# A change to a kernel

A Trainium2 kernel in raw Bass. Each change is traced through the code before it is run; then its result is given, and at the end why.

## The inputs

From the reference program:

~~~python
kernel_name = 'mk_macaron_d2_jaxref_r8_7416b0'
~~~

The reference program's inputs, by name, type and shape:

~~~text
L0_attn_x: float32 [4, 1024, 128]
L0_attn_Wq: float32 [128, 128]
L0_attn_bq: float32 [128]
L0_attn_Wk: float32 [128, 128]
L0_attn_bk: float32 [128]
L0_attn_Wv: float32 [128, 128]
L0_attn_bv: float32 [128]
L0_attn_Wo: float32 [128, 128]
L0_attn_bo: float32 [128]
L0_attn_projection: float32 [16, 32, 8]
L0_ffn_expert_sel: float32 [32, 128]
L0_ffn_keys: float32 [32, 128, 64]
L0_ffn_values: float32 [32, 64, 128]
L1_attn_P_q: float32 [16, 128, 64]
L1_attn_P_k: float32 [16, 128, 64]
L1_attn_P_v: float32 [16, 128, 64]
L1_attn_P_o: float32 [16, 128, 64]
L1_ffn_Wg: float32 [128, 8]
L1_ffn_W1: float32 [8, 128, 512]
L1_ffn_b1: float32 [8, 512]
L1_ffn_W2: float32 [8, 512, 128]
L1_ffn_b2: float32 [8, 128]
~~~

## The kernel

This version passes the check below. Parts that the changes do not touch are left out, as marked.

~~~python
from contextlib import ExitStack
from dataclasses import dataclass
from typing import Callable
import concourse.bass as bass
from concourse import mybir
F32 = mybir.dt.float32
F32R = mybir.dt.float32r
BF16 = mybir.dt.bfloat16
I32 = mybir.dt.int32
U32 = mybir.dt.uint32
ALU = mybir.AluOpType
ACT = mybir.ActivationFunctionType
AX = mybir.AxisListType
P = 128
BATCH, SEQ = 4, 1024
T = BATCH * SEQ
NT = T // P
BT = 4
BLK = BT * P
# ... lines 20 to 26 left out
KVW = HPC * HD0
# ... lines 28 to 34 left out
QT = SEQ // P
LOGIT_SCALE = 8.0
MASKED = 1e38
# ... lines 38 to 73 left out
def build(nc, I, out):
    top = ExitStack()
    def sb(name, shape, dt, stack=top):
        return stack.enter_context(nc.sbuf_tensor(name, shape, dt))
# ... lines 78 to 82 left out
        held.append(nc.alloc_semaphore(name))
        return held[-1]
    x = sb("x", [P, NT, P], F32)
    xh = sb("xh", [P, T], F32R)
    xl = sb("xl", [P, T], F32R)
    w32_mem = ExitStack()
    w32 = sb("w32", [P, 4, 2048], F32, w32_mem)
    w32_mem.close()
    wreg = sb("wreg", [P, 4, 2048], F32R)
    r = sb("r", [P, 2, BLK], F32)
    hg = sb("hg", [P, 2, BLK], F32)
    raw_mem = ExitStack()
    raw_all = sb("raw_all", [P, 4, H1 * DK], F32, raw_mem)
    raw_q, raw_k, raw_v, raw_o = (raw_all[:, k, :] for k in range(4))
    raw_mem.close()
    raw_flat = raw_all[:].rearrange("p a n -> p (a n)")
    HID = 5
    hidden = raw_flat[:, 0:HID * BLK].rearrange("p (s n) -> p s n", n=BLK)
    row_even = raw_flat[:, 4 * H1 * DK - 2 * BT * ROW:].rearrange("p (t c w) -> p t c w", t=BT, c=2)
    hh = sb("hh", [P, SLOTS, BLK], F32R)
    hl = sb("hl", [P, SLOTS, BLK], F32R)
    later_mem = ExitStack()
    later = sb("later", [P, T], F32, later_mem)
    later_mem.close()
    spare_sets_room = sb("spare_sets_room", [P, T], F32R)
    gate = sb("gate", [P, NT, 32], F32)
# ... lines 109 to 115 stand in the diff
    wg_centred = sb("wg_centred", [P, E1], F32)
    ln_eps = sb("ln_eps", [P, 1], F32)
    b1c = sb("b1c", [P, NF1], F32)
    b2c = sb("b2c", [P, E1], F32)
    kept_nb, kept_rs = sb("kept_nb", [P, NT], F32), sb("kept_rs", [P, NT], F32)
    weight2 = sb("weight2", [P, 2, NT], F32)
    answer = sb("answer", [P, 2, NT], I32)
    expert_of = sb("expert_of", [P, SPARSE + 2], I32)
    blank = sb("blank", [P, ROW], F32)
    row = sb("row", [P, BT, 2, ROW], F32)
    b1_now, b2_now = sb("b1_now", [P, 2, F1 // P], F32), sb("b2_now", [P, 2], F32)
    answer_to = sb("answer_to", [P, 2, BT], I32)
    rows = nc.dram_tensor("rows", [ROWS, ROW], F32, kind="Internal").ap()
    answers = nc.dram_tensor("answers", [2 * T, P], F32, kind="Internal").ap()
    st = sb("st", [P, BT, 6], F32)
    mv = sb("mv", [P, BT, 2], F32)
    var, rs, rt = (sb(n, [P, BT], F32) for n in ("var", "rs", "rt"))
    ed = sb("ed", [P, 2, BT, P], F32)
    xn = ed[:, 0]
    oT = ed[:, 1].rearrange("p t d -> p (t d)")
    psum = top.enter_context(nc.psum_tensor("psum", [P, 8, BLK], F32))
    def bank(k):
        return psum[:, k, :]
    def tiles(k):
        return psum[:, k, :].rearrange("p (t d) -> p t d", t=BT)
    def blk(i, n=BLK):
        return bass.ds(i * n, n)
    def spread_gates(pe, dst, i):
        for t in range(BT):
            one = gate[:, bass.ds(i * BT + t, 1), :].rearrange("p a e -> p (a e)")
            for c in range(P // E0):
                last = pe.matmul(dst[c * E0:(c + 1) * E0, t * P:(t + 1) * P], one, ident[:], start=True, stop=True)
# ... lines 148 to 197 left out
    def deviations(dve, then, some=slice(0, NT)):
# ... lines 199 to 222 left out
    def split_pe(pe, S, beside=None):
        for i in range(NB):
# ... lines 225 to 227 left out
            for t in range(BT):
                last = pe.transpose(tiles(i % 2)[:, t, :], ed[:, i % 2, t, :], ident[:])
# ... lines 230 to 280 left out
    def setup():
# ... lines 282 to 289 left out
        S = {n: sem("op_" + n) for n in names}
# ... lines 291 to 293 left out
        B_X, B_L, B_P, B_M, B_W, B_V = (0, 1), (2, 3), 4, 5, 6, 7
# ... lines 295 to 313 left out
            sp.dma_start(rawB1[:], I["L1_ffn_b1"].rearrange("e (q p) -> (e q) p", p=P)).then_inc(w_load, 16)
            sp.dma_start(rawB2[:], I["L1_ffn_b2"]).then_inc(w_load, 16)
            for k, n in enumerate("qkv"):
                sp.dma_start(rawA[:, k, :], I["L0_attn_W" + n]).then_inc(w_load, 16)
                sp.dma_start(bcol[:, k:k + 1], I["L0_attn_b" + n].rearrange("(p a) -> p a", a=1)).then_inc(w_load, 16)
            for k, n in enumerate("kv"):
                sp.dma_start(kv_bias[:, k * P:(k + 1) * P], I["L0_attn_b" + n].rearrange("(a p) -> a p", a=1).to_broadcast([P, P])
                             ).then_inc(w_load, 16)
            sp.dma_start(wo0[:], I["L0_attn_Wo"]).then_inc(w_load, 16)
            sp.dma_start(bo_all[:], I["L0_attn_bo"].rearrange("(a p) -> a p", a=1).to_broadcast([P, P])).then_inc(w_load, 16)
        def gpsimd(pool):
            n = 0
            def then(ins):
                nonlocal n
                n += 1
                ins.then_inc(fixed, 1)
                pool.wait_ge(fixed, n)
            def select(m, pattern, base, cm, op, fill):
                then(pool.affine_select(out=m, in_=m, compare_op=op, fill=fill, base=base,
                                        pattern=pattern, channel_multiplier=cm))
            then(pool.memset(ident[:], 0.0))
            select(ident[:], [[-1, P]], 0, 1, ALU.not_equal, 1.0)
            pool.memset(mean_of[:], 1.0 / P)
            pool.memset(ln_eps[:], LN_EPS)
            pool.memset(spare_p[:], 0.0).then_inc(consts, 1)
            then(pool.memset(before[:], 1.0))
# ... lines 340 to 346 stand in the diff
            select(pair_ones[:, H1 + 1:H1 + 2], [[0, 1]], -DK, 1, ALU.is_ge, 0.0)
            pool.iota(iota[:], [[1, 32]], base=0, channel_multiplier=0,
                      allow_small_or_imprecise_dtypes=True)
            pool.iota(iota8[:], [[1, E1]], base=-E1, channel_multiplier=0,
                      allow_small_or_imprecise_dtypes=True)
            pool.iota(answer[:], [[T, 2], [P, NT]], base=0, channel_multiplier=1)
            then(pool.memset(blank[:], 0.0))
            pool.memset(blank[:, P:], NOWHERE)
            then(pool.memset(headones[:], 1.0))
            v = headones[:].rearrange("p (g d) -> p g d", d=HD0)
            select(v, [[-HD0, H0], [0, HD0]], 0, 1, ALU.is_ge, 0.0)
            select(v, [[HD0, H0], [0, HD0]], HD0 - 1, -1, ALU.is_ge, 0.0)
            then(pool.memset(m32[:], 1.0))
            v = m32[:].rearrange("p (g d) -> p g d", d=HD0)
            select(v, [[-FEAT0, HPC], [0, HD0]], 0, 1, ALU.is_ge, 0.0)
            select(v, [[FEAT0, HPC], [0, HD0]], FEAT0 - 1, -1, ALU.is_ge, 0.0)
            then(pool.memset(ones32[:], 1.0))
            pool.wait_ge(p_load, 16)
            for c in range(NCH):
                then(pool.tensor_copy(bigP[:, c], rawP[:, c:c + 1, :].to_broadcast([P, H0, HD0])))
                select(bigP[:, c], [[-FEAT0, H0], [0, HD0]], FEAT0 * HPC * c, 1, ALU.is_ge, 0.0)
                select(bigP[:, c], [[FEAT0, H0], [0, HD0]], FEAT0 - 1 - FEAT0 * HPC * c, -1, ALU.is_ge, 0.0)
            pool.tensor_copy(iota[0:1, 0:1], iota[0:1, 0:1]).then_inc(consts, 1)
            def low(i):
                pool.wait_ge(S["xT_out"], i + 1)
                pool.wait_ge(S["xh_done"], i + 1)
                pool.tensor_tensor(xl[:, blk(i)], xT[:, blk(i)], xh[:, blk(i)].bitcast(F32), ALU.subtract)
            def rest_of(k, part, parts):
                hi, lo, w = weights[k]
                pool.wait_ge(cast, k + 1)
                step = w.shape[1] // parts
# ... lines 378 to 390 left out
        def tensor(pe):
            def turn(i):
                pe.wait_ge(S["xn_ready"], i + 1)
                wait_past(pe, S["xh_done"], i - 1)
                for t in range(BT):
                    last = pe.transpose(tiles(B_X[i % 2])[:, t, :], ed[:, i % 2, t, :], ident[:])
# ... lines 397 to 404 left out
            def small_ones():
# ... lines 406 to 408 left out
                for c in range(NCH):
                    last = pe.transpose(tiles(B_P)[:, c, :], bigP[:, c].rearrange("p h d -> p (h d)"), ident[:])
                last.then_inc(wp_done, 1)
                for k, n in enumerate((1, 0)):
                    last = pe.transpose(bank(B_W)[:, k * P:(k + 1) * P], rawA[:, n, :], ident[:])
                last.then_inc(wp_done, 1)
                pe.transpose(bank(B_M)[:, 0:NF1], rawB1[:], ident[0:NF1, 0:NF1])
                pe.transpose(bank(B_M)[:, NF1:NF1 + E1], rawB2[:], ident[0:E1, 0:E1])
# ... lines 417 to 430 left out
            pe.transpose(bank(B_P)[:, 0:E0], rawS[:], ident[0:E0, 0:E0]).then_inc(s_turned, 1)
# ... lines 432 to 442 left out
        def scalar(act):
# ... lines 444 to 460 left out
            def round_weights(k, load, count):
                hi, lo, w = weights[k]
                act.wait_ge(load, 16 * count)
# ... lines 464 to 472 left out
            def fold(k):
                act.wait_ge(folded, k + 1)
                if k < 2:
                    src = bank((B_V, B_W)[k])
                    act.activation(raw_fold[:, k, :], src, ACT.Copy).then_inc(fold_raw, 1)
                    act.activation((wkp, wqp)[k][:, 0], src, ACT.Copy).then_inc(fold_out, 1)
                elif k == 2:
                    act.activation(neg_bp[:], bank(B_P), ACT.Copy, scale=-1.0)
                    for c in range(NCH):
                        mine = slice(c * KVW, (c + 1) * KVW)
                        act.activation(bp_rows[mine, :], bank(B_P)[mine, c * P:(c + 1) * P], ACT.Copy)
                        act.activation(mask4[mine, :], headones[mine, :].rearrange("p (h d) -> p h d", d=HD0)
# ... lines 485 to 515 left out
            def then(ins):
                nonlocal n
                n += 1
                ins.then_inc(S["step"], 1)
                dve.wait_ge(S["step"], n)
# ... lines 521 to 554 left out
    def wait_past(e, semaphore, count):
        if not isinstance(count, int) or count > 0:
            e.wait_ge(semaphore, count)
# ... lines 558 to 561 left out
    def choose_gates(dve, k, S, gtok, left, parts=(0, 1, 2)):
# ... lines 563 to 577 left out
            dve.tensor_tensor(gate[:, blk(k, BT), :], gtok[:, :, 0:E0], left[:, :, 0:E0], ALU.subtract).then_inc(S["gate_set"], 1)
# ... lines 579 to 597 left out
    adj, both, sums, s1, s2 = (later[:, 8 * N + a:8 * N + a + w] for a, w in ((0, 2 * E1), (16, 2 * E1), (32, 2 * NT), (96, NT),
                                                                             (128, NT)))
# ... lines 600 to 603 left out
    def choose_step(dve, i, k, S, found):
# ... lines 605 to 617 left out
        def wide(v):
            return v[:].unsqueeze(2).to_broadcast([P, BT, E1])
        raw = found[:, RAW_AT:RAW_AT + BT * E1].rearrange("p (t e) -> p t e", t=BT)
        below = L[:, four, :]
        back8 = iota8[:].unsqueeze(1).to_broadcast([P, BT, E1])
        m1, m2 = (m16[:, c * E1:(c + 1) * E1, four].rearrange("p e t -> p t e") for c in range(2))
        before_e, behind_e = (run[:].rearrange("p (e k) -> p e k", e=E1 + 1)[:, a:a + E1, 0] for a in range(2))
        if k == 0:
            last = dve.tensor_reduce(most[:], raw, AX.X, ALU.max)
        elif k == 1:
            last = dve.tensor_tensor(below, raw, wide(most), ALU.subtract)
        elif k == 2:
            last = dve.scalar_tensor_tensor(eq[:], below, 0.0, back8, ALU.is_equal, ALU.mult)
        elif k in (3, 9):
            last = dve.tensor_reduce(top_at[:], eq[:], AX.X, ALU.min)
        elif k in (4, 10):
            last = dve.tensor_tensor(m1 if k == 4 else m2, back8, wide(top_at), ALU.is_equal)
        elif k == 5:
            last = dve.scalar_tensor_tensor(rest[:], m1, -3e38, below, ALU.mult, ALU.add)
        elif k == 6:
            last = dve.tensor_reduce(most[:], rest[:], AX.X, ALU.max)
        elif k == 7:
            last = dve.tensor_tensor(eq[:], rest[:], wide(most), ALU.is_equal)
# ... lines 641 to 650 left out
        elif k == 14:
            last = dve.tensor_tensor(place[:], place[:], shift[:].unsqueeze(2).to_broadcast([P, E1, 2 * BT]), ALU.add)
# ... lines 653 to 655 left out
        elif k == 16:
            last = dve.tensor_reduce(row_sum[:], place[:].rearrange("p e (c t) -> p c t e", c=2), AX.X, ALU.add)
# ... lines 658 to 671 left out
        at = i * BT + t
        last = act.activation(row_of(i)[:, t, :, 0:P], x[:, at:at + 1, :].to_broadcast([P, 2, P]), ACT.Identity,
                              bias=kept_nb[:, at:at + 1], scale=kept_rs[:, at:at + 1])
        last.then_inc(S["filled"], 1)
    def tag_rows(dve, i, S):
        wait_sent(dve, S, i)
        dve.tensor_copy(row_of(i)[:, :, :, P:].bitcast(I32), answer[:, :, blk(i, BT)].rearrange("p c t -> p t c").unsqueeze(3)
# ... lines 679 to 696 left out
    def experts(dve, S):
        n = 0
        def then(ins):
            nonlocal n
            n += 1
            ins.then_inc(S["end_step"], 1)
            dve.wait_ge(S["end_step"], n)
# ... lines 704 to 710 left out
        then(dve.tensor_tensor(near, shifted.unsqueeze(2).to_broadcast([P, 32, E1]),
                               last_of.unsqueeze(1).to_broadcast([P, 32, E1]), ALU.is_ge))
        then(dve.tensor_reduce(found, near, AX.X, ALU.add))
        then(dve.tensor_tensor(near, near, blocks.unsqueeze(1).to_broadcast([P, 32, E1]), ALU.mult))
        then(dve.tensor_reduce(first_of, near, AX.X, ALU.add))
# ... lines 716 to 724 left out
        def then(ins):
            nonlocal n
            n += 1
            ins.then_inc(S["pos_step"], 1)
            dve.wait_ge(S["pos_step"], n)
# ... lines 730 to 737 left out
    def answer_weights(dve, S):
        n = 0
        def then(ins):
            nonlocal n
            n += 1
            ins.then_inc(S["weight_step"], 1)
            dve.wait_ge(S["weight_step"], n)
        def wide(v):
            return v.unsqueeze(2).to_broadcast([P, NT, E1])
        M1, M2 = (m16[:, k * E1:(k + 1) * E1, :].rearrange("p e t -> p t e") for k in range(2))
        then(dve.tensor_tensor(pos2, pos2, adj[:].unsqueeze(2).to_broadcast([P, 2 * E1, NT]), ALU.add))
        then(dve.tensor_reduce(s1, G, AX.X, ALU.add))
        then(dve.reciprocal(s2, s1))
        then(dve.tensor_tensor(G, G, wide(s2), ALU.mult))
        then(dve.tensor_tensor(A, M1, M2, ALU.add))
        then(dve.tensor_tensor(A, A, G, ALU.mult))
        then(dve.tensor_reduce(s1, A, AX.X, ALU.add))
        then(dve.tensor_scalar(s1, s1, GATE_EPS, None, ALU.add))
        then(dve.reciprocal(s2, s1))
        then(dve.tensor_tensor(G, G, wide(s2), ALU.mult))
# ... lines 758 to 760 left out
        then(dve.tensor_reduce(sums, tmp.rearrange("p c e t -> p c t e"), AX.X, ALU.add))
        dve.tensor_scalar(weight2[:], sums, 0.5, None, ALU.mult).then_inc(S["weighted"], 1)
    def blank_rows(sp, blanked):
        with sp.Fori(0, ROWS // BLK) as k:
            sp.dma_start(rows[blk(k), :].rearrange("(t p) w -> p t w", p=P),
                         blank[:].unsqueeze(1).to_broadcast([P, BT, ROW])).then_inc(blanked, 16)
        sp.wait_ge(blanked, 16 * (ROWS // BLK))
    PAIRS = H1 // 2
# ... lines 769 to 781 left out
    def heads_pe(pe, H):
        pe.wait_ge(H["o_dealt"], 1)
        for k in range(2):
            for q in range(BT):
                last = pe.transpose(tiles(B_O[k])[:, q, :], dealt_o[:, (k * BT + q) * P:(k * BT + q + 1) * P], ident[:])
# ... lines 787 to 831 left out
    def gated(ph, ahead, choose_late, nf, up, dn, scale):
        names = ["up_done", "g_done", "g_copied", "hg_done", "hi_done", "lo_dve", "lo_pool", "dn_done", "oT_ready",
                 "back_done", "added", "xn_ready", "xT_done", "xh_done", "xl_done", "step", "blanked"]
        S = {n: sem(f"{ph}_{n}") for n in names}
# ... lines 836 to 864 left out
        def next_xT(pe, i):
            pe.wait_ge(S["xn_ready"], i + 1)
            wait_past(pe, S["xl_done"], i)
            for t in range(BT):
                last = pe.transpose(tiles(B_XT)[:, t, :], xn[:, t, :], ident[:])
# ... lines 870 to 898 left out
        def tensor(pe):
# ... lines 900 to 927 left out
            def back(i, first):
# ... lines 929 to 931 left out
                for t in range(BT):
                    last = pe.transpose(tiles(B_BACK)[:, t, :], oT[:, t * P:(t + 1) * P], ident[:])
# ... lines 934 to 1033 left out
    def sort_sems(ph, first):
        names = ("up_done", "g_done", "g_copied", "hid_done", "dn_done", "oT_ready", "back_done", "added", "step", "root", "scaled",
                 "xT_done", "xT_copied", "logit_done", "r_init", "pick_step", "place_step", "counted", "filled", "tagged", "spaced", "all_counted",
                 "end_step", "logits_scaled", "pos_step", "listed", "sorted", "exp_done")
        if first:
            names += ("routed", "gate_in", "cleared", "max_done", "top_set", "rest_set", "gate_set")
        S = {n: sem(f"{ph}_{n}") for n in names}
        S["sent"] = [sem(f"{ph}_sent{a}") for a in range(2)]
        return S
    def first_gates(S):
# ... lines 1044 to 1049 left out
        def squash(act, src):
            act.wait_ge(S["routed"], 1)
            act.activation(gtok[:, :, 0:E0], src[:, 0:P].rearrange("p (t e) -> p t e", t=BT), ACT.Sigmoid).then_inc(S["gate_in"], 1)
# ... lines 1053 to 1059 left out
        def copy(act, src):
            act.wait_ge(S["g_done"], 1)
            act.activation(hg[:, 1, :], src, ACT.Copy).then_inc(S["g_copied"], 1)
        return Gates(S, route, squash, choose, spread, copy)
    def sorted_ffn(S, nf, up, dn, relu, scale, first=False, ahead=None, closing=None, weights=None, used=()):
# ... lines 1065 to 1092 left out
        def tensor(pe):
# ... lines 1094 to 1122 left out
            def back(k):
# ... lines 1124 to 1127 left out
                for t in range(BT):
                    last = pe.transpose(tiles(B_TURN)[:, t, :], oT[:, t * P:(t + 1) * P], ident[:])
                last.then_inc(S["back_done"], 1)
            def turn_x(k):
                pe.wait_ge(S["added"], k + 1)
                for t in range(BT):
                    last = pe.transpose(tiles(B_TURN)[:, t, :], x[:, k * BT + t, :], ident[:])
# ... lines 1135 to 1143 left out
            def count(k):
# ... lines 1145 to 1150 left out
            for i in range(PERIODS):
                for j in range(nf):
# ... lines 1153 to 1164 left out
                    for k in last_apart(i, j, COUNT, LAST_COUNT):
                        count(k)
# ... lines 1167 to 1177 left out
        def scalar(act):
# ... lines 1179 to 1225 left out
            act.activation(G, L, ACT.Exp).then_inc(S["exp_done"], 1)
        def vector(dve):
# ... lines 1228 to 1280 left out
            dve.tensor_tensor(L, L, kept_rs[:].unsqueeze(2).to_broadcast([P, NT, E1]), ALU.mult).then_inc(S["logits_scaled"], 1)
            positions(dve, S)
        def gpsimd(pool):
# ... lines 1284 to 1289 left out
            for k in range(NB):
# ... lines 1291 to 1293 left out
                if k == 0:
                    for one in used:
                        pool.sem_clear(one)
# ... lines 1297 to 1306 left out
    UNROLL = SEQ // BLK
# ... lines 1308 to 1349 left out
    def linear_kv(ahead, late):
        names = ("kv_done", "f_done", "biased", "squared", "reduced", "rooted", "n_set", "inv", "spread", "scaled", "f_ready", "cleared",
                 "sums_done", "fin_step", "y_ready", "turned", "kept", "summed", "ks_read", "w_load")
        S = {n: sem(f"a0_{n}") for n in names}
# ... lines 1354 to 1366 left out
        def turn(pe, b):
            pe.wait_ge(S["y_ready"], b + 1)
            wait_past(pe, S["ks_read"], b)
            for k in range(2):
                last = pe.transpose(bank(B_T)[:, k * P:(k + 1) * P], y_sums[:, k * P:(k + 1) * P], ident[:])
# ... lines 1372 to 1377 left out
        def tensor(pe):
# ... lines 1379 to 1383 left out
            def keys_values(i):
                wait_past(pe, S["biased"], 2 * i)
                pe.wait_ge(ahead["xl_done"], i + 1)
                for t in range(BT):
                    half = t % 2 * 2 * P
                    token_major(bank(B_KV[t // 2])[:, half:half + 2 * P], KVT, i * BT + t).then_inc(S["kv_done"], 1)
# ... lines 1390 to 1393 left out
            def sums(i):
# ... lines 1395 to 1403 left out
                for t in range(BT):
                    for k in range(2):
                        for c in range(NCH):
                            if k == 0:
                                mine = v_scaled[:, i % 2, t * P + c * KVW:t * P + (c + 1) * KVW]
                            else:
                                mine = k_inv[i % 2][:, t, c, :]
                            last = pe.matmul(bank(B_X[b % 2])[c * KVW:(c + 1) * KVW, k * KVN:(k + 1) * KVN], mine,
                                             feat_k[i % 2][:, t, c, :], start=(u == 0 and t == 0 and k == 0),
                                             stop=(u == UNROLL - 1 and t == BT - 1), skip_group_check=True)
# ... lines 1414 to 1438 left out
        def gpsimd(pool):
# ... lines 1440 to 1443 left out
            for i in range(NB):
# ... lines 1445 to 1449 left out
                pool.tensor_tensor(xb, xb, bo_all[:].unsqueeze(1).to_broadcast([P, BT, P]), ALU.add)
        def scalar(act):
            for i in range(NB):
# ... lines 1453 to 1460 left out
                act.activation(k_inv[i % 2].rearrange("p t c (h d) -> p (t c h) d", d=HD0),
                               rn[:].unsqueeze(2).to_broadcast([P, BT * H0, HD0]), ACT.Copy).then_inc(S["spread"], 1)
                if i == 1:
                    late.scalar(act)
        def keep(dve, b):
            dve.wait_ge(S["turned"], b + 1)
            dve.tensor_tensor(kvbd[:, b].rearrange("p k (c w) -> p (k c) w", c=NCH),
                              bank(B_T)[:, 0:2 * P].rearrange("p (g w) -> p g w", w=KVW),
                              m32[:].unsqueeze(1).to_broadcast([P, 2 * NCH, KVW]), ALU.mult).then_inc(S["kept"], 1)
# ... lines 1470 to 1484 left out
        def vector(dve):
            def bias(i, a):
# ... lines 1487 to 1489 left out
                dve.tensor_tensor(kv_raw[:, :, 2 * a:2 * a + 2, :], bank(B_KV[a]).rearrange("p (t k n) -> p k t n", t=2, k=2),
                                  kv_bias[:].rearrange("p (k n) -> p k n", k=2).unsqueeze(2).to_broadcast([P, 2, 2, P]), ALU.add
# ... lines 1492 to 1498 left out
            def norms(i, n):
                if n == 0:
                    dve.wait_ge(S["squared"], i + 1)
                    wait_past(dve, S["rooted"], i)
                    dve.tensor_reduce(k_sum[:], k_sq.rearrange("p (g d) -> p g d", d=HD0), AX.X, ALU.add
# ... lines 1504 to 1513 left out
            def then(ins):
                nonlocal n
                n += 1
                ins.then_inc(S["fin_step"], 1)
                dve.wait_ge(S["fin_step"], n)
            def finish(b):
# ... lines 1520 to 1524 left out
                then(dve.tensor_reduce(v_sum[:], own_four[:], AX.X, ALU.add))
# ... lines 1526 to 1530 left out
                dve.tensor_scalar(y_sums[:, P:], y_sums[:, P:], YAT_EPS * SEQ, None, ALU.add).then_inc(S["y_ready"], 1)
# ... lines 1532 to 1575 left out
    def linear_q(ahead, end_pe, end_dve, gates):
        names = ("q_done", "squared", "nn_done", "rooted", "n_set", "s_done", "relu_done", "num_done", "den_done", "num_set", "den_step",
                 "den_set", "d_turned", "inv", "wide", "w_turned", "o_ready", "y_done", "added", "step", "root", "scaled", "xn_ready",
                 "xT_done", "xT_out", "xl_done")
        S = {n: sem(f"a0q_{n}") for n in names}
# ... lines 1581 to 1584 left out
        def turn_wide(pe, i):
            pe.wait_ge(S["wide"], i + 1)
            for t in range(BT):
                last = pe.transpose(tiles(B_T)[:, t, :], r_wide[:, t * P:(t + 1) * P], ident[:])
# ... lines 1589 to 1597 left out
        def next_xT(pe, i):
            pe.wait_ge(S["xn_ready"], BT * (i + 1))
            wait_past(pe, S["xT_out"], i)
            for t in range(BT):
                last = pe.transpose(tiles(B_XT)[:, t, :], xn[:, t, :], ident[:])
            last.then_inc(S["xT_done"], 1)
        def tensor(pe):
# ... lines 1605 to 1615 left out
            def attend(i, k):
# ... lines 1617 to 1621 left out
                for c in range(NCH):
                    mine = slice(c * KVW, (c + 1) * KVW)
                    last = pe.matmul(bank((B_NUM, B_DEN)[k])[mine, :], kvbd[:, i // UNROLL, k, mine], feat_q[i % 2][:, c, :],
                                     start=True, stop=True)
                last.then_inc(S["den_done" if k else "num_done"], 1)
            def turn_den(i):
# ... lines 1628 to 1633 left out
                for t in range(BT):
                    last = pe.transpose(tiles(B_T)[:, t, :], q_den[:, t * P:(t + 1) * P], ident[:])
# ... lines 1636 to 1672 left out
        def widen(act, i):
            act.wait_ge(S["inv"], i + 1)
            wait_past(act, S["w_turned"], i)
            act.activation(r_wide.rearrange("p (g d) -> p g d", d=HD0), rn[:].unsqueeze(2).to_broadcast([P, BT * H0, HD0]),
                           ACT.Copy).then_inc(S["wide"], 1)
# ... lines 1678 to 1746 left out
        def inverse(dve, i):
            dve.wait_ge(S["d_turned"], i + 1)
            wait_past(dve, S["wide"], i)
# ... lines 1750 to 1841 left out
        S = {n: sem(f"{ph}_{n}") for n in names}
# ... lines 1843 to 1845 left out
    def moe_experts(S, before):
# ... lines 1847 to 1857 left out
        class Block:
            def __init__(self, g, c, loop):
                self.g, self.c, self.loop = g, c, loop
                self.n, self.odd, self.half = 2 * g + c, c % 2, g + c // 2
# ... lines 1862 to 1867 left out
        def iterations(e, one):
            for c in (-1, 0, 1):
                one(Block(0, c, False))
            with e.Fori(1, (SPARSE - 1) // 2) as g:
                for a in range(2):
                    one(Block(g, a, True))
            for c in range(SPARSE - 1, SPARSE + 2):
                one(Block(0, c, False))
        def sync(sp):
# ... lines 1877 to 1879 left out
            def one(b):
# ... lines 1881 to 1885 left out
                if back.there():
                    if back.past(2):
                        sp.wait_ge(y_sent[back.odd], 16 * BT * back.half)
                    sp.dma_start(answer_to[:, back.odd, :].unsqueeze(2), rows_from(sp, back)[:, :, P:].bitcast(I32),
# ... lines 1890 to 1893 left out
            iterations(sp, one)
        def tensor(pe):
            def turn(b):
                pe.wait_ge(x_load[b.odd], 16 * (b.half + 1))
                if b.past(1):
                    pe.wait_ge(S["xl_done"], b.n)
                for t in range(BT):
                    last = pe.transpose(tiles(B_XT)[:, t, :], x_in[:, b.odd, t, :], ident[:])
# ... lines 1902 to 1925 left out
            def back(b):
# ... lines 1927 to 1929 left out
                for t in range(BT):
                    last = pe.transpose(tiles(B_BACK)[:, t, :], yT[:, t * P:(t + 1) * P], ident[:])
                last.then_inc(S["back_done"], 1)
            def one(b):
# ... lines 1934 to 1943 left out
            iterations(pe, one)
        def scalar(act):
# ... lines 1946 to 1972 left out
            def one(b):
# ... lines 1974 to 1985 left out
            iterations(act, one)
        def vector(dve):
# ... lines 1988 to 2018 left out
            def leave(b):
                dve.wait_ge(S["back_done"], b.n + 1)
                if b.past(2):
                    dve.wait_ge(y_sent[b.odd], 16 * BT * b.half)
                dve.tensor_copy(y_row[:, b.odd], tiles(B_BACK)).then_inc(S["y_out"], 1)
            def one(b):
# ... lines 2025 to 2053 left out
            iterations(dve, one)
            dve.wait_ge(before["exp_done"], 1)
            answer_weights(dve, S)
        def gpsimd(pool):
            def one(b):
                out = b + -2
                if out.there():
                    pool.wait_ge(S["y_out"], out.n + 1)
                    pool.wait_ge(to_load[out.odd], 16 * (out.half + 1))
# ... lines 2063 to 2072 left out
            for c in range(SPARSE + 2):
                one(Block(0, c, False))
        return Stage(S, tensor, scalar, vector, gpsimd, sync)
    def moe_combine(before, S, beside=None):
# ... lines 2077 to 2238 left out
        def tensor(pe):
            if final:
                return
            for i in range(NB):
                if i == 2 * PAIR + 1:
                    beside.next(pe)
                if i in by_act:
                    pe.wait_ge(S["xn_act"], by_act.index(i) + 1)
                else:
                    pe.wait_ge(S["xn_dve"], by_dve.index(i) + 1)
                if i == 2 * PAIR:
                    beside.out(pe)
                for t in range(BT):
                    last = pe.transpose(tiles(B_XT[i])[:, t, :], normal[:, i * BT + t, :], ident[:])
# ... lines 2253 to 2256 left out
    def softmax_diagonal(split, used):
        names = ("projected", "out_act", "out_dve", "k_hi", "k_lo", "q_hi", "q_lo", "multiplied", "scored", "mx_done", "diag_in",
                 "exp_done", "own_turned", "arg_set", "all_exp", "inverted", "p_set", "p_kept", "blanked")
        S = {n: sem(f"a1_{n}") for n in names}
        sets = [w[:].rearrange("p s n -> p (s n)")[:, k * SEQ:(k + 1) * SEQ] for w in (hh, hl) for k in range(2)]
        spare_sets = [spare_sets_room[:, k * SEQ:(k + 1) * SEQ] for k in range(4)]
        KH, KL, QH, QL = zip(sets, spare_sets)
        KF = (r[:].rearrange("p s n -> p (s n)"), row[:].rearrange("p s c w -> p (s c w)")[:, 0:SEQ])
# ... lines 2265 to 2267 left out
        arg, esum = gate[:, :, 0:H1], gate[:, :, H1:]
        PER = BATCH
        UNITS = PAIRS * PER
        BANKS = 8
        PROJECT = (("q", 1), ("k", 1), ("k", 0), ("q", 0))
        NP = len(PROJECT)
        ORDER = (1, 5, 6, 4, 2, 3, 7)
        LITTLE = {1: (1,), 2: (2, 0), 3: (3,)}
        DIAG, QUARTERS = 1, 4
# ... lines 2277 to 2281 left out
            return NP + u * PER_UNIT
        def project_bank(v, k):
            return (k if v == 0 else before_unit(v - 1) + k) % BANKS
        def first_bank(u, n):
            at = before_unit(u) + (NP if u < UNITS - 1 else 0) + sum(BANKS_OF[:n])
            return at % BANKS
        def scored_before(u, n, a):
            return u * NS + 2 * n + a
        def wide(q):
            return (q + 1) * P
        def big_scores(u, n, a):
            k = first_bank(u, n) + 2 * a
            return psum[:, k % BANKS:k % BANKS + 2, 0:wide(ORDER[n]) // 2]
        def small_scores(u, n, q, a):
            at = 3 * P if q == 0 else 0
            return psum[:, (first_bank(u, n) + a) % BANKS, at:at + wide(q)]
        def kept_at(w, u, q, a):
            g, b = which(u)
            return w[:, b * QT + q:b * QT + q + 1, 2 * g + a:2 * g + a + 1].rearrange("p t a -> p (t a)")
        def spare_of(u, a):
            return psum[:, (first_bank(u, ORDER.index(DIAG)) + a) % BANKS, 2 * P:]
        def which(u):
            return u % PAIRS, u // PAIRS
        def turned_own(src):
            return src.rearrange("p (k c e) -> p c k e", k=2, c=QUARTERS)[:, :, :, 0:H1]
        last_user = {}
# ... lines 2308 to 2320 stand in the diff
            e.wait_ge(S["projected"], v * NP + k + 1)
            wait_past(e, S["multiplied"], v - 1 if kind == "k" else v)
        def gpsimd(pool):
            def split(v):
                s = v % 2
                wait_out(pool, v, "k")
                if v >= 2:
                    pool.wait_ge(S["scored"], (v - 1) * NS)
                pool.tensor_copy(KH[s], KF[s]).then_inc(S["k_hi"], 1)
                pool.wait_ge(S["k_hi"], v + 1)
                pool.tensor_tensor(KL[s], KF[s], KH[s].bitcast(F32), ALU.subtract).then_inc(S["k_lo"], 1)
                wait_out(pool, v, "q")
                pool.tensor_copy(QH[s], QF).then_inc(S["q_hi"], 1)
                pool.wait_ge(S["q_hi"], v + 1)
                pool.tensor_tensor(QL[s], QF, QH[s].bitcast(F32), ALU.subtract).then_inc(S["q_lo"], 1)
                wait_past(pool, S["scored"], v and scored_before(v - 1, ORDER.index(DIAG), 1) + 1)
                pool.tensor_tensor(prod, QF, KF[s], ALU.mult).then_inc(S["multiplied"], 1)
            split(0)
            for u in range(1, UNITS):
                split(u)
                if u == UNITS // 2:
                    pool.wait_ge(S["blanked"], 16 * (ROWS // BLK))
                    for one in used:
                        pool.sem_clear(one)
        def sync(sp):
            blank_rows(sp, S["blanked"])
        def open_pe(pe):
            for k in range(NP):
                project(pe, 0, k)
        def next_pe(pe):
# ... lines 2351 to 2358 stand in the diff
            copy_out_dve(dve, 0)
        def turn_own(pe, b, dst):
            pe.wait_ge(S["diag_in"], (b + 1) * PAIRS)
            for k in range(2):
                last = pe.transpose(dst[:, k * P:(k + 1) * P], own[:, b % 2, k * P:(k + 1) * P], ident[:])
            return last
        def project(pe, v, k):
            kind, half = PROJECT[k]
            g, b = which(v)
            wh, wl = (all_w[:, 2 * (kind == "k") + w, g * P:(g + 1) * P] for w in range(2))
            at = slice(b * SEQ + half * BLK, b * SEQ + (half + 1) * BLK)
# ... lines 2370 to 2376 stand in the diff
        def tensor(pe):
            def passes(u):
                s = u % 2
# ... lines 2380 to 2385 stand in the diff
                steps = [(p, k) for p in range(3) for k in range(2)]
# ... lines 2387 to 2394 stand in the diff
                        last.then_inc(S["scored"], 1)
                for m in range(len(steps) + SKEW):
                    if m < len(steps):
                        step(0, m)
                    if m >= SKEW:
                        step(1, m - SKEW)
            def diagonals(u):
                g, b = which(u)
                pe.wait_ge(S["multiplied"], u + 1)
                for c in range(QUARTERS):
                    last = pe.matmul(spare_of(u, 1)[32 * c:32 * (c + 1), :], pair_ones[:, H1 - 2 * g:3 * H1 - 2 * g],
                                     prod[:, c * 2 * P:(c + 1) * 2 * P], start=True, stop=True)
# ... lines 2407 to 2415 stand in the diff
                            if p == 2 and q == LITTLE[ORDER[n]][-1] and q != DIAG:
                                last.then_inc(S["scored"], 1)
                if ORDER[n] == DIAG:
                    g, b = which(u)
                    if g == 0 and b > 0:
                        last = turn_own(pe, b - 1, spare_of(u, 0))
                    last.then_inc(S["scored"], 1)
                    diagonals(u)
            for u in range(UNITS):
                if 0 < u < UNITS - 1:
                    for k in range(NP):
                        project(pe, u + 1, k)
                if u == 0:
                    pe.wait_ge(split["xl_done"], NB)
                pe.wait_ge(S["k_lo"], u + 1)
                pe.wait_ge(S["q_lo"], u + 1)
                for n, q in enumerate(ORDER):
                    if q >= BT:
                        big(u, n)
                    else:
                        little(u, n)
# ... lines 2437 to 2448 stand in the diff
            return w[:, b * QT:(b + 1) * QT, :]
        def exp_own(act, b):
            act.wait_ge(S["arg_set"], b + 1)
            act.activation(batch_of(arg, b), batch_of(arg, b), ACT.Exp).then_inc(S["all_exp"], 1)
        def invert(dve, b):
            dve.wait_ge(S["exp_done"], (b + 1) * PAIRS * NS)
            dve.reciprocal(batch_of(esum, b), batch_of(esum, b)).then_inc(S["inverted"], 1)
        def divide(dve, b):
            dve.wait_ge(S["inverted"], b + 1)
            dve.wait_ge(S["all_exp"], b + 1)
            dve.tensor_tensor(batch_of(arg, b), batch_of(arg, b), batch_of(esum, b), ALU.mult).then_inc(S["p_set"], 1)
        def keep(dve, b):
            dve.wait_ge(S["p_set"], b + 1)
            dve.tensor_copy(batch_of(esum, b), batch_of(arg, b)).then_inc(S["p_kept"], 1)
        def arguments(dve, b, src):
            all_t = batch_of(arg, b).rearrange("p (c k) e -> p c k e", k=2)
            dve.wait_ge(S["exp_done"], (b + 1) * PAIRS * NS)
            dve.tensor_tensor(all_t, all_t, turned_own(src), ALU.subtract).then_inc(S["arg_set"], 1)
        B_OWN = 6
        def end_pe(pe, j):
            if j == 0:
                pe.wait_ge(S["exp_done"], UNITS * NS)
                turn_own(pe, PER - 1, bank(B_OWN)).then_inc(S["own_turned"], 1)
        def end_act(act, j):
            if j == 3:
                exp_own(act, PER - 1)
        def end_dve(dve, j):
            if j == 1:
                invert(dve, PER - 1)
            if j == 2:
                dve.wait_ge(S["own_turned"], 1)
                arguments(dve, PER - 1, bank(B_OWN)[:, 0:2 * P])
            if j == 5:
                divide(dve, PER - 1)
            if j == 6:
                keep(dve, PER - 1)
        def scalar(act):
            def exps(u, q, a, src):
                return act.activation(src, src, ACT.Exp, bias=kept_at(arg, u, q, a), scale=-1.0,
                                      accum_out=kept_at(esum, u, q, a))
            for u in range(UNITS):
                if u < UNITS - 1:
                    copy_out_act(act, u + 1)
                for n, q in enumerate(ORDER):
                    if n == 2 and u > 0 and u % PAIRS == 0:
                        exp_own(act, u // PAIRS - 1)
                    for a in range(2):
                        act.wait_ge(S["mx_done"], scored_before(u, n, a) + 1)
                        if q >= BT:
                            last = exps(u, q, a, big_scores(u, n, a))
                        else:
                            for one in LITTLE[q]:
                                last = exps(u, one, a, small_scores(u, n, one, a).unsqueeze(1))
# ... lines 2502 to 2509 stand in the diff
                    if b >= 2:
                        dve.wait_ge(S["arg_set"], b - 1)
                    last = dve.tensor_copy(own[:, b % 2, :], spare_of(u, 1))
                else:
                    dve.wait_ge(S["diag_in"], u)
                    last = dve.tensor_tensor(own[:, b % 2, :], spare_of(u, 1), own[:, b % 2, :], ALU.add)
                last.then_inc(S["diag_in"], 1)
            for u in range(UNITS):
                if u < UNITS - 1:
                    copy_out_dve(dve, u + 1)
                for n, q in enumerate(ORDER):
                    done = u // PAIRS - 1
                    if done >= 0 and n == 1 and u % PAIRS == 0:
                        invert(dve, done)
                    if done >= 0 and n == 1 and u % PAIRS == 1:
# ... lines 2525 to 2542 stand in the diff
    whole = sb("whole", [P, E1], I32)
    iota8 = sb("iota8", [P, E1], F32)
    ffn = dict(nf=NF0, up=(f_uph, f_upl), scale=0.5)
    heads = dict(nf=NF2, up=(v_h, v_l), scale=1.0)
    def program():
        opening, choose_late = setup()
        ffn_1, late = gated("f0", opening.S, choose_late, dn=(f_dnh, f_dnl), **ffn)
        keys, end_pe, end_dve = linear_kv(ffn_1.S, late)
        over = list(held)
        sort_S = sort_sems("f1", True)
        began = len(held)
        queries, q_late = linear_q(keys.S, end_pe, end_dve, first_gates(sort_S))
        over += held[began:]
        sort = sorted_ffn(sort_S, dn=f_dn, relu=True, first=True, ahead=queries.S, closing=q_late, weights=keys.S["w_load"], used=over, **ffn)
        free.extend(over)
        names = ("scaled", "summed", "added", "step", "measured", "gathered", "root", "shifted", "xn_act", "xn_dve", "xT_done", "xh_done",
                 "xl_done")
        split = {n: sem("m0c_" + n) for n in names}
        split["y_in"] = [sem(f"m0c_y_in{a}") for a in range(4)]
        E = experts_sems("m0e")
        used = [one for n, k in E.items() if n != "y_sent" for one in (k if isinstance(k, list) else [k])] + split["y_in"]
        E2 = dict(E, y_sent=[sem(f"m1e_y_sent{a}") for a in range(2)])
        experts_of = moe_experts(E, sort.S)
        softmax, unit_first, closing = softmax_diagonal(split, used)
        combine = moe_combine(experts_of.S, split, unit_first)
        sort_2 = sorted_ffn(sort_sems("a1o", False), dn=o_dn, relu=False, ahead=softmax.S, closing=closing, **heads)
        experts_2 = moe_experts(E2, sort_2.S)
        last = {n: sem("m1c_" + n) for n in ("summed", "added", "stored")}
# ... lines 2571 to 2643 left out
_OUTS = [((BATCH, SEQ, P), 'float32')]
def kernel(**inputs):
# ... lines 2646 to 2651 left out
    for name in _INS:
        a = _np.ascontiguousarray(inputs[name])
        arrays[f"in_{name}_dram"] = a
        args[name] = nc.dram_tensor(f"in_{name}_dram", a.shape, _mybir.dt.from_np(a.dtype), kind="ExternalInput").ap()
    (shape, dtype), = _OUTS
    out = nc.dram_tensor("out_0_dram", shape, _mybir.dt.from_np(_np.dtype(dtype)), kind="ExternalOutput").ap()
# ... lines 2658 to 2660 left out
~~~

## The check

Each version is built for the chip and then run in the instruction-level simulator with its race detector on. The run must end, and the outputs must be finite and agree with the reference within bounds. A version can fail by a data race, a semaphore race, a deadlock, NaN or inf, wrong values, a read of memory that it has not written, or a refusal by the build. The simulator fills memory that was never written with NaN and refuses most reads of bytes that still belong to an earlier tile. The race detector takes semaphore waits and drains, with what follows from them, as order. Queue order serves between TensorE's matmuls and transposes, except in the row-tile case below; on another engine it does not order a compute instruction's write after an earlier compute instruction's read, whatever the distance. It also counts as data races, when nothing orders them, two engines on one PSUM bank and 32-partition quadrant, reads included; two matmuls from different row tiles of one tiling mode into one bank and quadrant; and two Pool instructions in which different Q7 cores both read or both write the same 16 partitions, the cores being counted from each operand's start partition. A wait on an engine's compute instruction covers its earlier compute instructions. Most reads of SBUF or PSUM bytes last written under another tensor's name are refused, padding included.

## Change 1, to the kernel above

~~~diff
--- before.py
+++ after.py
@@ -109,7 +109,8 @@
     ident = sb("ident", [P, P], F32)
     before = sb("before", [P, P], BF16)
     onesb = sb("onesb", [P, P], BF16)
-    cmask = sb("cmask", [P, SEQ], BF16)
+    cmask = sb("cmask", [P, P], BF16)
+    ident16 = sb("ident16", [P, P], BF16)
     pair_ones = sb("pair_ones", [P, 3 * H1], F32)
     iota = sb("iota", [P, 32], F32)
     sel32 = sb("sel32", [P, E0], F32)
@@ -340,7 +341,8 @@
             select(before[:], [[1, P]], 0, -1, ALU.is_gt, 0.0)
             pool.memset(onesb[:], 1.0)
             then(pool.memset(cmask[:], 0.0))
-            select(cmask[:, SEQ - P:], [[-1, P]], 0, 1, ALU.is_ge, MASKED)
+            select(cmask[:], [[-1, P]], 0, 1, ALU.is_ge, MASKED)
+            then(pool.tensor_copy(ident16[:], ident[:]))
             then(pool.memset(pair_ones[:], 0.0))
             then(pool.memset(pair_ones[:, H1:H1 + 2], 1.0))
             select(pair_ones[:, H1:H1 + 1], [[0, 1]], DK - 1, -1, ALU.is_ge, 0.0)
@@ -2308,13 +2310,16 @@
         def wait_bank(pe, k, freed, count):
             if k in last_user:
                 pe.wait_ge(*last_user[k])
-            last_user[k] = (S[freed], count)
+            last_user[k] = (freed, count)
+        BY_ACT = (("k", 0),)
+        def out_sem(kind, half):
+            return S["out_act" if (kind, half) in BY_ACT else "out_dve"]
         def out_count(v, kind, half):
-            mine = [k for k, h in PROJECT if h == half]
-            return v * len(mine) + mine.index(kind) + 1
-        def wait_out(pool, v, kind):
-            pool.wait_ge(S["out_act"], out_count(v, kind, 0))
-            pool.wait_ge(S["out_dve"], out_count(v, kind, 1))
+            mine = [one for one in PROJECT if (one in BY_ACT) == ((kind, half) in BY_ACT)]
+            return v * len(mine) + mine.index((kind, half)) + 1
+        def wait_out(e, v, kind):
+            for half in range(2):
+                e.wait_ge(out_sem(kind, half), out_count(v, kind, half))
         def copy_of(v, kind, half):
             return (KF[v % 2] if kind == "k" else QF)[:, half * BLK:(half + 1) * BLK]
         def wait_copy(e, v, k, kind):
@@ -2351,8 +2356,8 @@
             for k in range(NP):
                 project(pe, 1, k)
         def open_out(pe):
-            pe.wait_ge(S["out_act"], out_count(0, "q", 0))
-            pe.wait_ge(S["out_dve"], out_count(0, "k", 1))
+            wait_out(pe, 0, "k")
+            wait_out(pe, 0, "q")
         def open_act(act):
             copy_out_act(act, 0)
         def open_dve(dve):
@@ -2370,7 +2375,7 @@
             to = project_bank(v, k)
             if k == 0 and v < 2:
                 pe.wait_ge(split["xl_done"], 2 if v == 0 else 4)
-            wait_bank(pe, to, "out_dve" if half else "out_act", out_count(v, kind, half))
+            wait_bank(pe, to, out_sem(kind, half), out_count(v, kind, half))
             pe.matmul(bank(to), wh, xl[:, at], start=True, stop=False)
             pe.matmul(bank(to), wl, xh[:, at], start=False, stop=False)
             pe.matmul(bank(to), wh, xh[:, at], start=False, stop=True).then_inc(S["projected"], 1)
@@ -2380,6 +2385,8 @@
                 return ((QH[s], KL[s]), (QL[s], KH[s]), (QH[s], KH[s]))
             def head(w, a, at, n):
                 return w[a * DK:(a + 1) * DK, at:at + n]
+            def hide(diagonal):
+                pe.matmul(diagonal, ident16[:], cmask[:], start=False, stop=False, skip_group_check=True)
             def big(u, n):
                 q = ORDER[n]
                 half = wide(q) // 2
@@ -2387,8 +2394,10 @@
                 def step(a, m):
                     p, k = steps[m]
                     qs, ks = passes(u)[p]
+                    if (p, k) == (2, 1):
+                        hide(big_scores(u, n, a)[:, 1, half - P:half])
                     if p == 0:
-                        wait_bank(pe, (first_bank(u, n) + 2 * a + k) % BANKS, "exp_done", scored_before(u, n, a) + 1)
+                        wait_bank(pe, (first_bank(u, n) + 2 * a + k) % BANKS, S["exp_done"], scored_before(u, n, a) + 1)
                     last = pe.matmul(big_scores(u, n, a)[:, k, :], head(qs, a, q * P, P),
                                      head(ks, a, k * half, half), start=(p == 0), stop=(p == 2))
                     if m == len(steps) - 1:
@@ -2407,9 +2416,12 @@
                 last.then_inc(S["scored"], 1)
             def little(u, n):
                 for a in range(2):
-                    wait_bank(pe, (first_bank(u, n) + a) % BANKS, "exp_done", scored_before(u, n, a) + 1)
+                    wait_bank(pe, (first_bank(u, n) + a) % BANKS, S["exp_done"], scored_before(u, n, a) + 1)
                 for q in LITTLE[ORDER[n]]:
                     for p, (qs, ks) in enumerate(passes(u)):
+                        if p == 2:
+                            for a in range(2):
+                                hide(small_scores(u, n, q, a)[:, wide(q) - P:])
                         for a in range(2):
                             last = pe.matmul(small_scores(u, n, q, a), head(qs, a, q * P, P), head(ks, a, 0, wide(q)),
                                              start=(p == 0), stop=(p == 2))
@@ -2437,12 +2449,12 @@
             pe.wait_ge(S["exp_done"], UNITS * NS - 2)
         def copy_out_act(act, v):
             for k, (kind, half) in enumerate(PROJECT):
-                if half == 0:
+                if (kind, half) in BY_ACT:
                     wait_copy(act, v, k, kind)
                     act.activation(copy_of(v, kind, half), bank(project_bank(v, k)), ACT.Copy).then_inc(S["out_act"], 1)
         def copy_out_dve(dve, v):
             for k, (kind, half) in enumerate(PROJECT):
-                if half == 1:
+                if (kind, half) not in BY_ACT:
                     wait_copy(dve, v, k, kind)
                     dve.tensor_copy(copy_of(v, kind, half), bank(project_bank(v, k))).then_inc(S["out_dve"], 1)
         def batch_of(w, b):
@@ -2502,8 +2514,12 @@
                         last.then_inc(S["exp_done"], 1)
         def vector(dve):
             def lowest(u, q, a, src):
-                mask = cmask[:, SEQ - wide(q):].rearrange("p (k n) -> p k n", k=src.shape[1])
-                return dve.tensor_tensor_reduce(src, src, mask, 1.0, 3e38, ALU.add, ALU.min, kept_at(arg, u, q, a))
+                return dve.tensor_reduce(kept_at(arg, u, q, a), src, AX.XY, ALU.min)
+            def lowest_two(u, n, q):
+                g, b = which(u)
+                at = 3 * P if q == 0 else 0
+                src = psum[:, first_bank(u, n):first_bank(u, n) + 2, at:at + wide(q)]
+                return dve.tensor_reduce(arg[:, b * QT + q, 2 * g:2 * g + 2], src, AX.X, ALU.min)
             def add_own(u):
                 g, b = which(u)
                 if g == 0:
@@ -2525,18 +2541,20 @@
                         divide(dve, done)
                     if done >= 0 and n == 3 and u % PAIRS == 1:
                         keep(dve, done)
-                    for a in range(2):
-                        dve.wait_ge(S["scored"], scored_before(u, n, a) + 1)
-                        if q == DIAG and a == 0 and u > 0 and u % PAIRS == 0:
-                            arguments(dve, u // PAIRS - 1, spare_of(u, 0))
-                        if q == DIAG and a == 1:
-                            add_own(u)
-                        if q >= BT:
-                            last = lowest(u, q, a, big_scores(u, n, a))
-                        else:
-                            for one in LITTLE[q]:
-                                last = lowest(u, one, a, small_scores(u, n, one, a).unsqueeze(1))
-                        last.then_inc(S["mx_done"], 1)
+                    if q >= BT:
+                        for a in range(2):
+                            dve.wait_ge(S["scored"], scored_before(u, n, a) + 1)
+                            lowest(u, q, a, big_scores(u, n, a)).then_inc(S["mx_done"], 1)
+                        continue
+                    dve.wait_ge(S["scored"], scored_before(u, n, 0) + 1)
+                    if q == DIAG and u > 0 and u % PAIRS == 0:
+                        arguments(dve, u // PAIRS - 1, spare_of(u, 0))
+                    dve.wait_ge(S["scored"], scored_before(u, n, 1) + 1)
+                    for one in LITTLE[q]:
+                        last = lowest_two(u, n, one)
+                    last.then_inc(S["mx_done"], 2)
+                    if q == DIAG:
+                        add_own(u)
         opening = Opening(open_pe, open_act, open_dve, open_out, next_pe)
         closing = Beside(end_pe, end_act, end_dve)
         return Stage(S, tensor, scalar, vector, gpsimd, sync), opening, closing
~~~

### Trace

1. Hunks, in order.
 - Allocation: `cmask` shrinks from [P, SEQ] to [P, P] BF16; `ident16` [P, P] BF16 is new.
 - Pool setup: the select covers all of `cmask`; `ident16` is copied from `ident`.
 - `wait_bank`, `BY_ACT`, `out_sem`, `out_count`, `wait_out`: only ("k", 0) stays on ScalarE; the other three copies go to `out_dve`.
 - `open_out`, `project`: use the new semaphores.
 - `hide` in `big` and `little`: a bf16 matmul adds the mask into score banks.
 - `copy_out_act`, `copy_out_dve`: split by `BY_ACT`.
 - `lowest`, `lowest_two`: plain min reductions in place of the masked one.
 - `vector` loop: small units reduce both heads at once, increment `mx_done` by 2, and call `add_own` last.

2. Space and the new constants. `cmask` goes from 2048 to 256 bytes per partition and `ident16` adds 256, so the total falls. `then(pool.memset(cmask[:], 0.0))` and the select keep 0 where p - j >= 0 and put MASKED elsewhere. `ident16` is written by a copy after `select(ident[:], ...)` was waited on through `fixed`. The later `consts` increment on Pool follows every one of these waits. The bytes are written under their own names, in SBUF, by an engine that reaches SBUF.

3. Does the mask matmul give the right values? `ident16.T @ cmask` is `cmask`; the products are 0 or 1e38 rounded to bf16, all finite, and 0 times 1e38 is 0. For `big`, q = 4: `wide` = 640, `half` = 320, and the diagonal keys 512..639 are columns 192..319 of k = 1, which is `[:, 1, half - P:half]`. For q = 7, `half` = 512 and columns 384..511 are keys 896..1023. For `little`, q = 2 hides columns 256..383; q = 0 sits at 384..511 and hides all of it. The values agree.

4. Does `hide` land in an open group? It has `start=False`, issued at p = 2 after the p = 0 matmul with `start=True` set the bits, and before the `stop` matmul. The Trainium skill's PSUM page says a matmul without `first_mm` adds where the bit is set. For `LITTLE[2] = (2, 0)`, the q = 0 start clears bits of the bank after q = 2 has finished, and clearing leaves data. `hide` contracts all 128 rows, while the head matmuls take one head's DK rows, so it is another tiling mode and not a second row tile of one mode; each bank keeps a single head. This closes.

5. Copy counts. PROJECT is q1, k1, k0, q0. On `out_dve`, `mine` is q1, k1, q0, so q0 of v = 0 needs 3, of v = 1 needs 6, and of the last v, 3v + 3. `copy_out_dve` issues in that same order, three per v. On `out_act`, k0 needs v + 1. `wait_out(pool, v, "q")` waits `out_dve` at 3v + 3 and then 3v + 1, both reachable. `project` takes the same semaphore as the copy of its bank. `QF` overwriting is still held by `wait_copy` on `multiplied`. No count disagrees.

6. `lowest_two`: for q = 1 the source is psum banks `first_bank`, `first_bank + 1`, [P, 2, 256], reduced on X to [P, 2] at `arg[:, b * QT + q, 2 * g:2 * g + 2]`, the same two columns `kept_at` names for a = 0, 1. Could the slice run past bank 7? ORDER[0] = 1 for u = 0 begins at `before_unit(0) + NP`, which is 8 and so bank 0. The later positions depend on lines left out (`BANKS_OF`). `lowest` uses AX.XY over [P, 2, half], giving one value. Each reduction has a single PSUM input and an SBUF output.

7. `mx_done` counts. ScalarE waits `scored_before(u, n, a) + 1`, which for u = 0, n = 0 is 1 then 2. A single increment by 2 on the last reduction satisfies both, and totals remain 2 per n. The skill's overview says compute semaphores increment by 1; whether the builder objects to 2 is not shown in the printed lines, so nothing follows from that here.

8. Order around `add_own`. Previously the a = 1 iteration called `add_own(u)` before `lowest(..., 1, ...)`, whose `mx_done` increment released ScalarE. The new lines are `last.then_inc(S["mx_done"], 2)` and only then `if q == DIAG: add_own(u)`. Does anything keep ScalarE off that bank?
 - `add_own` reads `spare_of(u, 1)`, which is bank `(first_bank(u, ORDER.index(DIAG)) + 1) % BANKS`, columns 256..511, all partitions. For u = 0 that is bank 1.
 - ScalarE at u = 0, n = 0, a = 1 waits `mx_done` >= 2, then runs `exps(u, 1, 1, small_scores(0, 0, 1, 1))`, which reads and writes bank 1, columns 0..255, all partitions.
 - The increment is on the reduction, so it covers that instruction and earlier ones, not the later `tensor_copy`.

9. Testing for a closing wait. `add_own` for g = 0, b = 0 has no wait at all; for b >= 2 it waits `arg_set`, and for g > 0 `diag_in` at u. None is an `exp_done` wait. ScalarE's loop waits only on `mx_done` in these lines before the exp; `diag_in`, the increment of `add_own`, is waited on in `turn_own` and by VectorE. ScalarE's `copy_out_act(act, 1)` comes earlier and waits on `projected` and `multiplied`, which come from TensorE and Pool and do not follow `add_own`. The copy and the exp of bank 1 are therefore unordered. The PSUM page says two engines on one bank and quadrant collide even at disjoint columns, reads against reads included.

10. Other consequence. `wait_bank` frees this bank for TensorE on `exp_done`, which used to imply that `add_own` had finished. It no longer does, so a later write of the bank also lacks that order, unless another chain supplies it. `arguments` on `spare_of(u, 0)` still precedes the reduction that releases ScalarE, so that one closes.

11. Weighing. Steps 2 to 6 close as far as printed. Step 8 stands already at u = 0, the first small unit, and recurs in every unit, with no wait on any schedule; the increment by 2 in step 7 is only a slight doubt about the build. The forecast is a reported race between VectorE's read of the diagonal columns and ScalarE's exp in the same PSUM bank.

Verdict before the run: it fails with a data race (chance of passing: 4 in 100).

### Result

The version failed with a data race.

~~~text
PsumBankConflict: PSUM bank conflict (core 0): Activation READ(psum) and the earlier DVE READ(psum) both use PSUM bank 1, partitions 0-31, and nothing orders them: the earlier instruction is DVE instruction #1874 and engine Activation is only synchronized with DVE instructions through #1873.
Prior Instruction I-16160 : DVE TensorCopy out=[dt.float32@own_set:[[512, 128], [1, 256]]] in=[dt.float32@psum_set+768:[[4096, 128], [1, 256]]]  update:S[f0_back_done]++1
Current Instruction I-11062 : ACT Activation wait:S[f0_added]>=2 out=[dt.float32@psum_set+512:[[4096, 128], [1, 256]], dt.float32@gate_set+49:[[1024, 128], [1, 1]]] in=[dt.float32@psum_set+512:[[4096, 128], [1, 256]], dt.float32@gate_set+33:[[1024, 128], [1, 1]], -1, 0] func=ActivationFunctionType.Exp  update:S[f0_oT_ready]++1
~~~

## Trying a fix

Step 8 found this fault. DVE TensorCopy #1874 is `add_own(0)` reading bank 1 columns 256..511. Activation's wait for 2 covers DVE only through #1873, the `lowest_two` reduction carrying `mx_done`. `add_own` must precede that reduction, after the second `scored` wait.

~~~diff
--- before.py
+++ after.py
@@ -2551,9 +2551,9 @@
                         arguments(dve, u // PAIRS - 1, spare_of(u, 0))
                     dve.wait_ge(S["scored"], scored_before(u, n, 1) + 1)
+                    if q == DIAG:
+                        add_own(u)
                     for one in LITTLE[q]:
                         last = lowest_two(u, n, one)
                     last.then_inc(S["mx_done"], 2)
-                    if q == DIAG:
-                        add_own(u)
         opening = Opening(open_pe, open_act, open_dve, open_out, next_pe)
         closing = Beside(end_pe, end_act, end_dve)
~~~

The `mx_done` wait now covers the earlier `add_own`, and `exp_done` again carries that order to TensorE. The second `scored` wait still precedes the copy. `arg_set` and `diag_in` waits keep their former order, so no cycle or count is added. The remaining risk is a hidden fault in the bf16 mask matmuls, the later bank positions or the AX.XY reduction, since the first run stopped at unit 0. Chance of passing: 87 in 100.

The patched version passed the check.

The pass confirms that putting the copy before the releasing reduction orders both accesses. It cures the fault on printed lines; the patched version was not run on a chip. It gives up one overlap: the merged release now holds the exp of head a = 0, in the other bank, until `add_own` is done too. The printed code shows no second place to mend. The mask matmuls and the split of the copies passed only together with the rest.

## Why change 1 failed

The rule: two engines on one PSUM bank and 32-partition quadrant need an order, reads against reads and disjoint columns included. The check's text and the Trainium skill's PSUM page agree on it. Before the change, `add_own(u)` stood ahead of the a = 1 `lowest`, whose increment released ScalarE.

A chip would be harmed if the two accesses overlap: the PSUM page measured `PSUM_COLLISION` for ScalarE-read with VectorE-read, with mostly wrong data read (this kernel not run on a chip).

The trace in hindsight. Steps 8 and 9 decided it. Step 9 has a false detail: `copy_out_act(act, 1)` "waits on `projected` and `multiplied`". For ("k", 0) at v = 1 the count is v - 1 = 0, and `wait_past` skips it, so only `projected` is waited on; the finding stands. Step 7's doubt is settled: the increment of 2 built, and the patched version keeps it. Step 6's bank positions after the first rested on left-out lines. Step 10 named a second gap, TensorE reusing the bank on `exp_done`; in the patched version `add_own` again precedes the `mx_done` release, so that implication is back.

To carry over. When per-head increments are merged into one, check every access, read or write, that the releasing engine makes to a bank and quadrant that the other engine uses, even at other columns. See that it is issued no later than the compute instruction carrying the increment that releases the other engine, or that another wait orders the two.
